# Graph network message passing, layernorm, equivariant edge convolution, second layernorm

A Trainium2 kernel in raw Bass, and a series of changes to it. Each change is traced through the code, then its result is given.

The kernel makes two passes over 98 groups of 512 edges, and each pass repeats for `n_sweeps` windows of `WIN` destination nodes, a count read at run time. In pass one `sp` loads indices, destinations and edge features into four slots, `pool` gathers source rows, `pe` multiplies, `dve` adds into `pre`, `act` applies Relu, and `pe` sums the messages into nodes through the one-hot matrices in `hot`; in slot 0, groups 4, 8 and so on to 96 obtain their source rows by a one-hot matmul instead of a gather. Pass two, where every group is gathered, works likewise with products of spherical harmonics and learned weights, and each pass is followed by a layernorm. Every engine has its own program, and only semaphores order them: `count` gives a threshold counted in groups, several semaphores are seeded by `dve` with the number of free buffers, and `windows_set` marks each new set of windows.

## The inputs

The reference program's inputs, by name, type and shape:

~~~text
x: float32 [3125, 32]
src: int32 [50000]
dst: int32 [50000]
edge_attr_16: float32 [50000, 16]
edge_attr_4: float32 [50000, 4]
edge_attr_8: float32 [50000, 8]
L0_gnn_W1m: float32 [80, 64]
L0_gnn_b1m: float32 [64]
L0_gnn_W2m: float32 [64, 32]
L0_gnn_b2m: float32 [32]
L0_gnn_W1u: float32 [64, 64]
L0_gnn_b1u: float32 [64]
L0_gnn_W2u: float32 [64, 32]
L0_gnn_b2u: float32 [32]
L1_gnn_fc_w1: float32 [8, 256]
L1_gnn_fc_w2: float32 [256, 256]
~~~

## The kernel

This version passes the check below. Parts that the changes do not touch are left out, as marked.

~~~python
from contextlib import ExitStack
import numpy as np
import concourse.bass as bass
from concourse import mybir
ALU = mybir.AluOpType
ACT = mybir.ActivationFunctionType
AX_X = mybir.AxisListType.X
F32 = mybir.dt.float32
BF16 = mybir.dt.bfloat16
I32 = mybir.dt.int32
I16 = mybir.dt.int16
P = 128
N, D = 3125, 32
E = 50000
TILES = 4
GE = TILES * P
NG = -(-E // GE)
EP = NG * GE
DEF, DEA, DES = 16, 4, 8
WIN = 32
KW = WIN + DEF
NO_DST = 1 << 20
OFF_TABLE = 3200
NB = -(-(OFF_TABLE + WIN) // P)
NT = NB * P
HB = NB // 2
DH = 64
HID = 256
MUL = 8
QUADS = P // D
QP = P // QUADS
HALF = HB * QP
NCH = NT // 2 // HALF
SLOTS = 4
LEAD = 2
ROUNDS = (NG - LEAD) // SLOTS
SPLIT = 3
KS = SPLIT * SPLIT * DES
EC = EP // 16
EPS = 1e-5
HSCALE = float(np.sqrt(2.0) / (np.sqrt(DES) * np.sqrt(HID)))
OSCALE = float(1.0 / np.sqrt(E / N))
C_S = float(np.sqrt(1.0 / 128.0)) * HSCALE * OSCALE
C_V = float(np.sqrt(3.0 / 128.0) / np.sqrt(3.0)) * HSCALE * OSCALE
C_S3 = C_S / float(np.sqrt(3.0))
MAX_SWEEPS = -(-N // WIN)
PICKER = LEAD + 2
STEPS = SLOTS - 1
assert LEAD + ROUNDS * SLOTS == NG and LEAD == NG % SLOTS == 2 and N <= OFF_TABLE and NB == 2 * HB
class Group:
    def __init__(self, p, i, c):
        self.p, self.i, self.c = p, i, c
        self.slot = c % SLOTS
    def back(self, n):
        return Group(self.p, self.i, self.c - n)
    @property
    def at(self):
        return self.i * SLOTS + self.c
    def count(self, more):
        return self.p * NG + self.i * SLOTS + (self.c + 1 + more)
    def slot_used(self):
        return self.count(SLOTS - NG % SLOTS if self.c < NG % SLOTS else 0)
    def filled(self, each):
        uses = len(range(self.slot, NG, SLOTS))
        return self.p * (uses * each) + self.i * each + (self.c // SLOTS + 1) * each
    @property
    def picks(self):
        return self.c == PICKER
    @property
    def prepares(self):
        ends = isinstance(self.i, int) and self.i == ROUNDS - 1 and self.c >= SLOTS
        return self.slot < STEPS and not ends
    @property
    def set(self):
        return self.i + self.c // SLOTS
    def piece(self, more):
        return self.p * ROUNDS * STEPS + self.set * STEPS + (self.slot + 1 + more)
    def sets(self, more):
        return self.p * ROUNDS + self.i + (self.c // SLOTS + more)
    def filled_unpicked(self, each):
        assert not self.picks
        return self.filled(each) if self.slot != PICKER % SLOTS else (self.p + 1) * each
def sweep(eng, p, step, drain):
    for c in range(LEAD):
        step(Group(p, 0, c))
    with eng.Fori(0, ROUNDS - 1) as i:
        for c in range(LEAD, LEAD + SLOTS):
            step(Group(p, i, c))
    for c in range(LEAD, LEAD + SLOTS):
        step(Group(p, ROUNDS - 1, c))
    drain(Group(p, 0, NG))
def gnn_program(nc, x_t, x_rows, src_g, src_row, dst_row, dst_tiles, ef_t, sh_tiles, es_t,
                W1m, W1m_src_by_i, b1m, W2m_t, b2m, W1u, b1u, W2u, b2u, fc_w1, fc_w2, fold_rows, out):
    with ExitStack() as ctx:
        def sb(name, shape, dt=F32):
            return ctx.enter_context(nc.sbuf_tensor(name, shape, dt))
        def sem(name):
            return ctx.enter_context(nc.semaphore(name))
        def sems(name):
            return [sem(f"{name}{s}") for s in range(SLOTS)]
        src_table = nc.dram_tensor("src_table", [NT, DH], F32).ap()
        dst_table = nc.dram_tensor("dst_table", [NT, DH], F32).ap()
        x1_table = nc.dram_tensor("x1_table", [NT, D], F32).ap()
        es_parts = nc.dram_tensor("es_parts", [SPLIT * DES, EP], BF16).ap()
        range_rows = nc.dram_tensor("range_rows", [NG, 2], I32).ap()
# ... lines 106 to 139 left out
        part_node = sb("part_node", [P, 1])
        dst_g = sb("dst_g", [NG, GE], I32)
        dst_in = sb("dst_in", [NG, GE])
        ranges = sb("ranges", [NG, 2], I32)
        range_row = sb("range_row", [1, NG, 2], I32)
        spans = sb("spans", [1, NG])
        span = sb("span", [1, 1])
        windows = sb("windows", [1, 1])
        reached = sb("reached", [1, MAX_SWEEPS])
        sweeps = sb("sweeps", [1, 1], I32)
        range_all = sb("range_all", [P, NG, 2], I32)
        base = sb("base", [P, NG])
        base_at = sb("base_at", [1, NG], I32)
        shift = sb("shift", [P, 1])
        node_of = sb("node_of", [P, NG])
        dst_l = sb("dst_l", [P, NG, TILES], I32)
        neg_rel = sb("neg_rel", [P, NG, TILES])
        es = sb("es", [P, EC])
        esp = [sb(f"esp{n}", [P, EC], BF16) for n in range(SPLIT)]
        sh = sb("sh", [P, NG * TILES, DEA])
        sh8 = sb("sh8", [P, NG * TILES, 2 * DEA])
        src_i = [sb(f"src_i{s}", [P, TILES], I32) for s in range(SLOTS)]
        src_i1 = [sb(f"src_i1{s}", [P, TILES], I32) for s in range(SLOTS)]
        dst_b = [sb(f"dst_b{s}", [P, GE], I32) for s in range(SLOTS)]
        hot_t = [sb(f"hot_t{s}", [KW, GE]) for s in range(SLOTS)]
        hot = [sb(f"hot{s}", [P, TILES, WIN]) for s in range(SLOTS)]
        d_win = [sb(f"d_win{s}", [KW, DH]) for s in range(SLOTS)]
        gat0 = [sb(f"gat0{s}", [P, TILES, DH]) for s in range(SLOTS)]
# ... lines 168 to 173 left out
        x_parts = (hid1_both[:, :, :, :].rearrange("p b c e -> p (b c e)")[:, 0:NB * SPLIT * D // 2].bitcast(BF16)
                   .rearrange("p (b s f) -> p b s f", s=SPLIT, f=D))
        away = sb("away", [P, TILES, WIN])
        feat = [sb(f"feat{b}", [P, TILES, 5 * MUL]) for b in range(2)]
        vv = sb("vv", [P, TILES, 3, MUL])
# ... lines 179 to 187 left out
        big = [ctx.enter_context(nc.psum_tensor(f"big{n}", [P, 1024], F32)) for n in range(3)]
        small = [ctx.enter_context(nc.psum_tensor(f"small{n}", [P, 512], F32)) for n in range(2)]
# ... lines 190 to 209 left out
        tab_zero, scal_feats, indices_seen, w_out_set, w1_in, std_warm = (sem(n) for n in ("tab_zero", "scal_feats", "indices_seen", "w_out_set", "w1_in", "std_warm"))
        src_in, dstb_in, pre_in, gathered0, es_landed, gathered1 = (
            sems(n) for n in ("src_in", "dstb_in", "pre_in", "gathered0", "es_landed", "gathered1"))
        src1_in = sems("src1_in")
        hot_ready, pre_mm, pre_sum, relu0, seg0, added0 = (
            sem(n) for n in ("hot_ready", "pre_mm", "pre_sum", "relu0", "seg0", "added0"))
        upd_mm, upd_w_mm, upd_w_set, upd_relu, y_mm, centred, squared, var_set, std_set, x1_set, x1_out = (
            sem(n) for n in ("upd_mm", "upd_w_mm", "upd_w_set", "upd_relu", "y_mm", "centred", "squared", "var_set", "std_set", "x1_set",
                             "x1_out"))
        hid_mm, relu1, w_mm, prods, hot1, msgs, seg1, added1 = (
            sem(n) for n in ("hid_mm", "relu1", "w_mm", "prods", "hot1", "msgs", "seg1", "added1"))
        srcb_in, pick_ready, pick_used, slot_seen, picked_set, w_src_in, x_in_nm, x_cast, x_left, rel_set = (
            sem(n) for n in ("srcb_in", "pick_ready", "pick_used", "slot_seen", "picked_set", "w_src_in", "x_in_nm",
# ... lines 223 to 229 left out
        def _(sp):
            sp.dma_start(xt1[:, :], x_t).then_inc(x_in, 16)
            sp.dma_start(dst_g[:, :], dst_row.rearrange("(g e) -> g e", g=NG)).then_inc(dst_grouped, 16)
            sp.dma_start(dst_l[:, :, :].rearrange("p g t -> p (g t)"), dst_tiles).then_inc(dst_by_tile, 16)
            sp.wait_ge(ranges_set, 2)
            sp.dma_start(range_rows, ranges[:, :]).then_inc(ranges_out, 16)
            sp.wait_ge(ranges_out, 16)
            sp.dma_start(range_row[:, :, :], range_rows.rearrange("(a g) r -> a g r", a=1)).then_inc(range_row_in, 16)
            sp.dma_start(range_all[:, :, :].rearrange("p g r -> p (g r)"),
                         range_rows.rearrange("g r -> (g r)").partition_broadcast(P)).then_inc(range_all_in, 16)
            sp.wait_ge(table_dve, 4)
            sp.dma_start(src_table.rearrange("(p b) f -> p (b f)", b=NB),
                          tables[:, 1, :, :].rearrange("p b f -> p (b f)")).then_inc(src_table_out, 16)
            sp.wait_ge(sweeps_set, 1)
            n_sweeps = sp.value_load(sweeps[0:1, 0:1], min_val=1, max_val=MAX_SWEEPS)
            def load_edges0(g):
                sp.wait_ge(pre_sum, g.slot_used())
                sp.sem_inc(slot_seen, 1)
                if not g.picks:
                    sp.dma_start(src_i[g.slot][:, :], src_g[bass.ds(g.at, 1), :, :].rearrange("a p t -> (a p) t")).then_inc(src_in[g.slot], 16)
                sp.dma_start(dst_b[g.slot][:, :],
                             dst_row[bass.ds(g.at * GE, GE)].partition_broadcast(P)).then_inc(dstb_in[g.slot], 16)
                sp.dma_start(hot_t[g.slot][WIN:KW, :], ef_t[:, bass.ds(g.at * GE, GE)]).then_inc(pre_in[g.slot], 16)
            def load_window(g):
                if g.c == 0:
                    sp.wait_ge(dst_table_out, 16)
                    sp.wait_ge(windows_set, g.p + 1)
                    sp.sem_inc(slot_seen, 1)
                first = sp.value_load(base_at[0:1, bass.ds(g.at, 1)], min_val=0, max_val=OFF_TABLE)
                sp.dma_start(d_win[g.slot][0:WIN, :], dst_table[bass.ds(first, WIN), :]).then_inc(pre_in[g.slot], 16)
            def load0(g):
                load_edges0(g)
                if g.c >= 1:
                    load_window(g.back(1))
                if g.slot == 0 and g.prepares:
                    sp.wait_ge(rel_set, g.sets(1))
                    sp.sem_inc(slot_seen, 1)
                    first = (g.at + SLOTS) * GE
                    sp.dma_start(src_b[:, :], src_row[bass.ds(first, GE)].partition_broadcast(P)).then_inc(srcb_in, 16)
            with sp.Fori(0, n_sweeps) as p:
                sweep(sp, p, load0, lambda g: load_window(g.back(1)))
            sp.dma_start(fold[:, :], fold_rows).then_inc(nodes_in, 16)
            w2_rows = fc_w2.rearrange("(c p) n -> p c n", c=2)
            sp.dma_start(w2[:, :, 0:64], w2_rows[:, :, 64:128]).then_inc(mlp1_w, 16)
            sp.dma_start(w2[:, :, 64:128], w2_rows[:, :, 0:64]).then_inc(mlp1_w, 16)
            sp.dma_start(w2[:, :, 128:256], w2_rows[:, :, 128:256]).then_inc(mlp1_w, 16)
            sp.wait_ge(w1_parts, SPLIT)
            for j in range(SPLIT):
                for i in range(SPLIT):
                    r = (j * SPLIT + i) * DES
                    sp.dma_start(w1s[r:r + DES, :], w1p[j][:, :]).then_inc(w1_stacked, 16)
            def load1(g):
                sp.wait_ge(msgs, g.slot_used())
                sp.dma_start(src_i1[g.slot][:, :], src_g[bass.ds(g.at, 1), :, :].rearrange("a p t -> (a p) t")).then_inc(src1_in[g.slot], 16)
                if g.c == 0:
                    sp.wait_ge(es_parts_out, 16 * SPLIT)
                for j in range(SPLIT):
                    sp.dma_start(es_in[g.slot][j * SPLIT * DES:(j + 1) * SPLIT * DES, :],
                                 es_parts[:, bass.ds(g.at * GE, GE)]).then_inc(es_landed[g.slot], 16)
            with sp.Fori(0, n_sweeps) as p:
                sweep(sp, p, load1, lambda g: None)
            sp.wait_ge(out_set, 1)
            full = N // NB
            sp.dma_start(out[0:full * NB, :].rearrange("(p b) f -> p (b f)", b=NB),
                         out_sb[0:full, :, :].rearrange("p b f -> p (b f)")).then_inc(out_done, 16)
            sp.dma_start(out[full * NB:N, :].rearrange("(a b) f -> a (b f)", a=1),
                         out_sb[full:full + 1, 0:N - full * NB, :].rearrange("p b f -> p (b f)")).then_inc(out_done, 16)
            sp.wait_ge(out_done, 32)
        @block.gpsimd
        def _(pool):
            pool.iota(iota_i[:, :], [[1, P]], base=0, channel_multiplier=0).then_inc(iotas, 1)
            pool.iota(part_i[:, :], [[0, 1]], base=0, channel_multiplier=1).then_inc(iotas, 1)
            pool.wait_ge(iotas, 2)
            for n, rows in enumerate((w_upd[DH:P - D, :], upd_in[0:P - D, :], sums1[:, :])):
                pool.memset(rows, 0.0).then_inc(cleared, 1)
                pool.wait_ge(cleared, n + 1)
            for d in d_win:
                pool.dma_start(d[WIN:KW, :], W1m[2 * D:2 * D + DEF, :]).then_inc(ef_w, 16)
            for n in range(QUADS):
                pool.dma_start(w_src[n * D:(n + 1) * D, :], W1m_src_by_i).then_inc(w_src_in, 16)
            pool.wait_ge(sweeps_set, 1)
            n_sweeps = pool.value_load(sweeps[0:1, 0:1], min_val=1, max_val=MAX_SWEEPS)
            pool.wait_ge(src_table_out, 16)
            def gather0(g):
                if g.picks:
                    return
                pool.wait_ge(src_in[g.slot], g.filled_unpicked(16))
                pool.sem_inc(indices_seen, 1)
                for t in range(TILES):
                    pool.indirect_dma_start(
                        out=gat0[g.slot][:, t, :], out_offset=None, in_=src_table,
                        in_offset=bass.IndirectOffsetOnAxis(ap=src_i[g.slot][:, t:t + 1], axis=0),
                    ).then_inc(gathered0[g.slot], 16)
            with pool.Fori(0, n_sweeps) as p:
                sweep(pool, p, gather0, lambda g: None)
            pool.wait_ge(x1_out, 16)
            def gather1(g):
                pool.wait_ge(src1_in[g.slot], g.filled(16))
                pool.sem_inc(indices_seen, 1)
                for t in range(TILES):
                    pool.indirect_dma_start(
                        out=gat1[g.slot][:, t, :], out_offset=None, in_=x1_table,
                        in_offset=bass.IndirectOffsetOnAxis(ap=src_i1[g.slot][:, t:t + 1], axis=0),
                    ).then_inc(gathered1[g.slot], 16)
            with pool.Fori(0, n_sweeps) as p:
                sweep(pool, p, gather1, lambda g: None)
        @block.tensor
        def _(pe):
# ... lines 338 to 341 left out
            for k, (h, f) in enumerate(table_parts):
                for q in range(QUADS):
                    mm = pe.matmul(banks[k][q * QP:(q + 1) * QP, 0:HALF], w_tab[:, f * D:(f + 1) * D],
                                   xt_by_b[:, h * HB:(h + 1) * HB, q * QP:(q + 1) * QP], start=True, stop=True)
                mm.then_inc(table_ps, 1)
            pe.wait_ge(upd_w, 16 * 9)
# ... lines 348 to 356 left out
            def pre_products(g):
                pe.wait_ge(pre_in[g.slot], g.filled(32))
                pe.wait_ge(hot_ready, g.count(0))
                pe.wait_ge(pre_sum, g.count(SLOTS - 2))
                for t in range(TILES):
                    pre_t = pre_ps[g.slot % 2][:, t * DH:(t + 1) * DH]
                    mm = pe.matmul(pre_t, hot_t[g.slot][:, t * P:(t + 1) * P], d_win[g.slot][:, :], start=True,
                                   stop=not g.picks)
                    if g.picks:
                        if t == 0:
                            pe.wait_ge(picked_set, g.sets(1))
                        mm = pe.matmul(pre_t, picked_t[:, t * P:(t + 1) * P], w_src[:, :], start=False, stop=True)
                mm.then_inc(pre_mm, 1)
            def pick_rows(g):
                pe.wait_ge(pick_ready, g.piece(0))
                if g.slot == 0:
                    pe.wait_ge(picked_set, g.sets(1))
                for b in step_blocks[g.slot]:
                    for n in range(SPLIT):
                        k = b * SPLIT + n
                        q = k % QUADS
                        mm = pe.matmul(banks[0][q * D:(q + 1) * D, :], x_parts[:, b, n, :], pick[:, b, :],
                                       start=k < QUADS, stop=k + QUADS >= NB * SPLIT)
                mm.then_inc(pick_used, 1)
            def sum0(g):
                pe.wait_ge(relu0, g.count(0))
                pe.wait_ge(hot0, g.count(1))
                pe.wait_ge(added0, g.count(0))
                for t in range(TILES):
                    mm = pe.matmul(small[g.slot % 2][0:DH + 1, 0:WIN], hid[g.slot % 2][:, t, :], hot[g.slot][:, t, :],
                                   start=t == 0, stop=t == TILES - 1)
                mm.then_inc(seg0, 1)
            def step0(g):
                if g.c >= 2:
                    sum0(g.back(2))
                pre_products(g)
                if g.c >= 1 and g.back(1).prepares:
                    pick_rows(g.back(1))
            def drain0(g):
                sum0(g.back(2))
                sum0(g.back(1))
            with pe.Fori(0, n_sweeps) as p:
                sweep(pe, p, step0, drain0)
            pe.wait_ge(added0, n_sweeps * NG + 2)
            pe.wait_ge(nodes_in, 32)
            pe.wait_ge(cleared, 3)
# ... lines 403 to 418 left out
            def hidden1(g):
                pe.wait_ge(es_landed[g.slot], g.filled(16 * SPLIT))
                pe.wait_ge(relu1, g.count(0))
                for c in range(2):
                    mm = pe.matmul(hid_ps[:, c * GE:(c + 1) * GE], w1s[:, c * P:(c + 1) * P], es_in[g.slot][:, :],
                                   start=True, stop=True)
                mm.then_inc(hid_mm, 1)
            def weights1(g):
                pe.wait_ge(relu1, g.count(1))
                pe.wait_ge(prods, g.count(0))
                for t in range(TILES):
                    for c in range(2):
                        mm = pe.matmul(w_ps[g.slot % 2][:, t, :], hid1[g.slot % 2][:, c, t * P:(t + 1) * P],
                                       w2[:, c, :], start=c == 0, stop=c == 1)
                mm.then_inc(w_mm, 1)
            def sum1(g):
                pe.wait_ge(msgs, g.count(SLOTS))
                pe.wait_ge(hot1, g.count(1))
                pe.wait_ge(added1, g.count(0))
                for t in range(TILES):
                    mm = pe.matmul(small[g.slot % 2][t % 2 * 2 * D:(t % 2 + 1) * 2 * D, 0:WIN], msg[g.slot % 2][:, t, :],
                                   hot[g.slot][:, t, :], start=t < 2, stop=t >= 2)
                mm.then_inc(seg1, 1)
            def step1(g):
                hidden1(g)
                if g.c >= 1:
                    weights1(g.back(1))
                if g.c >= 2:
                    sum1(g.back(2))
            def drain1(g):
                weights1(g.back(1))
                sum1(g.back(2))
                sum1(g.back(1))
            with pe.Fori(0, n_sweeps) as p:
                sweep(pe, p, step1, drain1)
            pe.wait_ge(added1, n_sweeps * NG + 2)
            sums_by_b = sums1[:, :].rearrange("k (p b) -> k b p", b=NB)
            for h in range(2):
                for q in range(QUADS):
                    mm = pe.matmul(banks[h][q * QP:(q + 1) * QP, 0:HALF], fold[:, :],
                                   sums_by_b[:, h * HB:(h + 1) * HB, q * QP:(q + 1) * QP], start=True, stop=True)
                mm.then_inc(fold_mm, 1)
        @block.scalar
        def _(act):
# ... lines 463 to 476 left out
            def split_x(n):
                if n:
                    act.wait_ge(x_left, n)
                act.activation(x_parts[:, :, n, :], (x_rest if n else x_nm)[:, :, :], ACT.Copy).then_inc(x_cast, 1)
            def split_es(n):
                for k, cols in enumerate(es_chunks):
                    if n:
                        act.wait_ge(es_rest, (n - 1) * len(es_chunks) + k + 1)
                    act.activation(esp[n][:, cols], es[:, cols], ACT.Copy).then_inc(es_cast, 1)
# ... lines 486 to 499 left out
            act.wait_ge(sweeps_set, 1)
            n_sweeps = act.value_load(sweeps[0:1, 0:1], min_val=1, max_val=MAX_SWEEPS)
            def relu_0(g):
                act.wait_ge(pre_sum, g.count(SLOTS))
                act.wait_ge(seg0, g.count(0))
                act.activation(hid[g.slot % 2][:, :, 0:DH], pre[g.slot % 2][:, :, :], ACT.Relu).then_inc(relu0, 1)
            def one_hots(g, made, ready):
                act.wait_ge(ready, g.count(0))
                for t in range(TILES):
                    last = act.activation(away[:, t, :], iota[:, 0:WIN], ACT.Square,
                                          bias=neg_rel[:, bass.ds(g.at, 1), t:t + 1].rearrange("p a b -> p (a b)"))
                last.then_inc(made, 1)
                act.wait_ge(made, g.count(0))
                act.activation(hot[g.slot][:, :, :], away[:, :, :], ACT.Relu, scale=-1.0, bias=1.0).then_inc(ready, 1)
            def step0(g):
                if g.c < LEAD:
                    act.wait_ge(seg0, g.count(0))
                one_hots(g, hot_away0, hot0)
                if g.c == PICKER - 1:
                    act.wait_ge(pick_used, g.back(1).piece(STEPS))
                    act.wait_ge(pre_mm, g.count(PICKER - g.c - SLOTS))
                    act.activation(picked_t[:, :], banks[0], ACT.Copy).then_inc(picked_set, 1)
                relu_0(g)
            with act.Fori(0, n_sweeps) as p:
                act.wait_ge(windows_set, p + 1)
                sweep(act, p, step0, lambda g: None)
            act.wait_ge(es_cast, SPLIT * len(es_chunks))
            for n in range(SPLIT):
                act.dma_start(es_parts[n * DES:(n + 1) * DES, :].rearrange("f (c e) -> (f c) e", e=EC),
                              esp[n][:, :]).then_inc(es_parts_out, 16)
            act.dma_start(sh[:, :, :].rearrange("p t k -> p (t k)"), sh_tiles).then_inc(sh_loaded, 16)
            for c in range(NCH):
# ... lines 532 to 535 left out
            def norm_parts(turn):
                for h in range(2):
                    half = slice(h * HB, (h + 1) * HB)
                    act.wait_ge(centred, 2 * turn + h + 1)
                    act.activation(y[:, half, :], yy[:, half, :], ACT.Square).then_inc(squared, 1)
                for h in range(2):
                    half = slice(h * HB, (h + 1) * HB)
                    act.wait_ge(var_set, 2 * turn + h + 1)
                    act.activation(std[:, half], squares[:, half], ACT.Sqrt, scale=1.0 / D,
                                   bias=eps[:, :]).then_inc(std_set, 1)
            norm_parts(0)
            act.wait_ge(x1_set, 1)
            act.dma_start(x1_table.rearrange("(p b) f -> p (b f)", b=NB),
                          x1[:, :, :].rearrange("p b f -> p (b f)")).then_inc(x1_out, 16)
            act.wait_ge(sh_loaded, 16)
            act.activation(sh8[:, :, 0:1], sh[:, :, 0:1], ACT.Copy, scale=C_S).then_inc(sh_scaled, 1)
            act.activation(sh8[:, :, 1:DEA], sh[:, :, 1:DEA], ACT.Copy, scale=C_S3).then_inc(sh_scaled, 1)
            act.activation(sh8[:, :, DEA:2 * DEA], sh[:, :, :], ACT.Copy, scale=C_V).then_inc(sh_scaled, 1)
            def relu_1(g):
                act.wait_ge(hid_mm, g.count(0))
                act.wait_ge(w_mm, g.count(0))
                act.activation(hid1[g.slot % 2][:, :, :].rearrange("p c e -> p (c e)"), hid_ps[:, :],
                               ACT.Relu).then_inc(relu1, 1)
            def hot_1(g):
                act.wait_ge(seg1, g.slot_used())
                one_hots(g, hot_away, hot1)
            def scale_1(g):
                act.wait_ge(gathered1[g.slot], g.filled(16 * TILES))
                act.wait_ge(prods, g.count(0))
                for t in range(TILES):
                    last = act.activation(feat[g.slot % 2][:, t, MUL:5 * MUL], gat1[g.slot][:, t, :], ACT.Copy,
                                          scale=sh8[:, bass.ds(g.at * TILES + t, 1), 0:1].rearrange("p a b -> p (a b)"))
                last.then_inc(scaled_feats, 1)
            def step1(g):
                relu_1(g)
                hot_1(g)
                scale_1(g)
            with act.Fori(0, n_sweeps) as p:
                act.wait_ge(windows_set, n_sweeps + p + 2)
                sweep(act, p, step1, lambda g: None)
            norm_parts(1)
        @block.vector
        def _(dve):
            done = [0]
            def link(ins):
                done[0] += 1
                ins.then_inc(dve_chain, 1)
                dve.wait_ge(dve_chain, done[0])
            for s, n in ((pre_sum, SLOTS), (added0, 2), (seg0, 2), (relu1, 1), (prods, 2), (msgs, SLOTS),
                         (added1, 2), (w_mm, 2), (seg1, SLOTS), (hot1, 1), (pick_used, STEPS), (picked_set, 1), (rel_set, 1), (hot0, 1)):
                dve.sem_inc(s, n)
            link(dve.memset(w_tab[D:D + 1, DH:2 * DH], 0.0))
# ... lines 588 to 603 left out
            def evacuate(k):
                h, f = table_parts[k]
                dve.wait_ge(table_ps, k + 1)
                nc.vector.transpose(tables[:, f // 2, h * HB:(h + 1) * HB, f % 2 * D:(f % 2 + 1) * D],
                                    banks[k][:, 0:HALF].rearrange("p (b f) -> p b f", f=D)).then_inc(table_dve, 1)
            for k in range(4):
# ... lines 610 to 612 left out
            link(dve.tensor_reduce(span[:, :], spans[:, :], AX_X, ALU.max))
            link(dve.tensor_scalar(reached[:, :], iota[0:1, 0:MAX_SWEEPS], float(WIN), span[:, 0:1], ALU.mult, ALU.is_le))
            link(dve.tensor_reduce(windows[:, :], reached[:, :], AX_X, ALU.add))
            dve.tensor_copy(sweeps[:, :], windows[:, :]).then_inc(sweeps_set, 1)
            dve.wait_ge(range_all_in, 16)
            dve.wait_ge(dst_by_tile, 16)
            def set_windows(sweep_no):
                if not isinstance(sweep_no, int):
                    dve.wait_ge(shifted, sweep_no)
                dve.tensor_scalar(base[:, :], range_all[:, :, 0], shift[:, 0:1], None, ALU.add).then_inc(window_base, 1)
                dve.wait_ge(window_base, sweep_no + 1)
                dve.tensor_scalar(node_of[:, :], base[:, :], part[:, 0:1], None, ALU.add)
                dve.tensor_scalar(base_at[:, :], base[0:1, :], float(OFF_TABLE), None, ALU.min)
                first = base[:, :, None].to_broadcast([P, NG, TILES])
                dve.tensor_tensor(neg_rel[:, :, :], first, dst_l[:, :, :], ALU.subtract).then_inc(windows_set, 1)
                dve.wait_ge(windows_set, sweep_no + 1)
                dve.tensor_scalar(shift[:, :], shift[:, :], float(WIN), None, ALU.add).then_inc(shifted, 1)
            set_windows(0)
            for k in range(4, 8):
# ... lines 632 to 634 left out
            for n in range(SPLIT - 1):
# ... lines 636 to 638 left out
                dve.wait_ge(x_cast, n + 1)
                dve.tensor_tensor(x_rest[:, :, :], (x_rest if n else x_nm)[:, :, :], x_parts[:, :, n, :],
                                  ALU.subtract).then_inc(x_left, 1)
            dve.wait_ge(upd_w, 16 * 9)
# ... lines 643 to 647 left out
            def pick_hots(g):
                if g.slot == 0:
                    dve.wait_ge(srcb_in, g.sets(1) * 16)
                    dve.tensor_scalar(src_rel[:, :], src_b[:, :], part_node[:, 0:1], None, ALU.subtract).then_inc(rel_set, 1)
                    dve.wait_ge(rel_set, g.sets(2))
                dve.wait_ge(pick_used, g.piece(0))
                for b in step_blocks[g.slot]:
                    last = dve.tensor_scalar(pick[:, b, :], src_rel[:, :], float(b), None, ALU.is_equal)
                last.then_inc(pick_ready, 1)
            def one_hots(g):
                dve.wait_ge(dstb_in[g.slot], g.filled(16))
                dve.tensor_scalar(hot_t[g.slot][0:WIN, :], dst_b[g.slot][0:WIN, :], node_of[0:WIN, bass.ds(g.at, 1)], None,
                                  ALU.is_equal).then_inc(hot_ready, 1)
            def sum_pre(g):
                dve.wait_ge(pre_mm, g.count(0))
                into = pre[g.slot % 2][:, :, :].rearrange("p t f -> p (t f)")
                if g.picks:
                    dve.tensor_copy(into, pre_ps[g.slot % 2]).then_inc(pre_sum, 1)
                else:
                    dve.wait_ge(gathered0[g.slot], g.filled_unpicked(16 * TILES))
                    dve.tensor_tensor(into, pre_ps[g.slot % 2], gat0[g.slot][:, :, :].rearrange("p t f -> p (t f)"),
                                      ALU.add).then_inc(pre_sum, 1)
            def add_to_nodes(g, first, acc, rows, summed, credit, added):
                dve.wait_ge(summed, g.count(credit))
                dve.wait_ge(added, g.count(1))
                there = acc[0:rows, bass.ds(first, WIN)]
                dve.tensor_tensor(there, there, small[g.slot % 2][0:rows, 0:WIN], ALU.add).then_inc(added, 1)
            def add0(g):
                first = dve.value_load(base_at[0:1, bass.ds(g.at, 1)], min_val=0, max_val=OFF_TABLE)
                add_to_nodes(g, first, upd_in, DH + 1, seg0, 2, added0)
            def step0(g):
                one_hots(g)
                if g.c >= 1:
                    sum_pre(g.back(1))
                if g.prepares:
                    pick_hots(g)
                if g.c >= 2:
                    add0(g.back(2))
            def drain0(g):
                add0(g.back(2))
                sum_pre(g.back(1))
                add0(g.back(1))
            def next0(g):
                drain0(g)
                set_windows(g.p + 1)
            with dve.Fori(0, n_sweeps) as p:
                sweep(dve, p, step0, next0)
            def centre(rows):
                link(dve.tensor_reduce(total[:, :], rows[:, :, :], AX_X, ALU.add))
                link(dve.scalar_tensor_tensor(out=x_cen[:, :, :], in0=total[:, :, None].to_broadcast([P, NB, D]),
                                              scalar=-1.0 / D, in1=rows[:, :, :], op0=ALU.mult, op1=ALU.add))
            def layernorm(src, src_ready, turn, normed):
                halves = [slice(h * HB, (h + 1) * HB) for h in range(2)]
                for h, half in enumerate(halves):
                    dve.wait_ge(src_ready, h + 1)
# ... lines 703 to 707 left out
                for h, half in enumerate(halves):
                    dve.wait_ge(std_set, 2 * turn + h + 1)
                    link(dve.reciprocal(rstd[:, half], std[:, half]))
                    last = normed(half, rstd[:, half])
                return last
            def to_x1(half, r):
                return dve.tensor_tensor(x1[:, half, :], yy[:, half, :], r[:, :, None].to_broadcast([P, HB, D]), ALU.mult)
            dve.wait_ge(nodes_in, 32)
            link(dve.tensor_tensor(x_nm[:, :, :], x_nm[:, :, :], b_out[:, None, :].to_broadcast([P, NB, D]), ALU.add))
# ... lines 717 to 723 left out
            def times_v2(g):
                dve.wait_ge(vec_sums, g.count(0))
                m = msg[g.slot % 2]
                h = sh8[:, bass.ds(g.at * TILES, TILES), DEA + 1:2 * DEA]
                dve.tensor_tensor(m[:, :, 5 * MUL:8 * MUL].rearrange("p t (i w) -> p t i w", i=3),
                                  m[:, :, None, MUL:2 * MUL].to_broadcast([P, TILES, 3, MUL]),
                                  h[:, :, :, None].to_broadcast([P, TILES, 3, MUL]), ALU.mult).then_inc(msgs, 1)
            def step1(g):
                f, m, w, rows = feat[g.slot % 2], msg[g.slot % 2], w_ps[g.slot % 2], gat1[g.slot]
                v2 = sh8[:, bass.ds(g.at * TILES, TILES), 1:DEA]
                if g.c >= 2:
                    first = dve.value_load(base_at[0:1, bass.ds(g.back(2).at, 1)], min_val=0, max_val=OFF_TABLE)
                dve.wait_ge(gathered1[g.slot], g.filled(16 * TILES))
                dve.tensor_tensor(vv[:, :, :, :], rows[:, :, MUL:D].rearrange("p t (i u) -> p t i u", i=3),
                                  v2[:, :, :, None].to_broadcast([P, TILES, 3, MUL]), ALU.mult).then_inc(vec_feats, 1)
# ... lines 739 to 765 left out
            def drain1(g):
                times_v2(g.back(1))
                for n in (2, 1):
                    first = dve.value_load(base_at[0:1, bass.ds(g.back(n).at, 1)], min_val=0, max_val=OFF_TABLE)
                    add_to_nodes(g.back(n), first, sums1, P, seg1, SLOTS, added1)
                set_windows(n_sweeps + g.p + 2)
            with dve.Fori(0, n_sweeps) as p:
                sweep(dve, p, step1, drain1)
            def to_out(half, r):
                dve.tensor_tensor(out_sb[:, half, 0:MUL], yy[:, half, 0:MUL], r[:, :, None].to_broadcast([P, HB, MUL]),
                                  ALU.mult)
                return dve.tensor_tensor(out_sb[:, half, MUL:D].rearrange("p b (u i) -> p b i u", i=3),
                                         yy[:, half, MUL:D].rearrange("p b (i u) -> p b i u", i=3),
                                         r[:, :, None, None].to_broadcast([P, HB, 3, MUL]), ALU.mult)
            layernorm(banks, fold_mm, 1, to_out).then_inc(out_set, 1)
def kernel(x, src, dst, edge_attr_16, edge_attr_4, edge_attr_8, L0_gnn_W1m, L0_gnn_b1m, L0_gnn_W2m, L0_gnn_b2m,
# ... lines 782 to 784 left out
    def padded(a, rows, fill=0):
        a = np.asarray(a)
        full = np.full((rows,) + a.shape[1:], fill, a.dtype)
        full[:a.shape[0]] = a
        return full
# ... lines 790 to 816 left out
    ins = {n: nc.dram_tensor(f"in_{n}", a.shape, mybir.dt.from_np(a.dtype), kind="ExternalInput").ap()
           for n, a in arrays.items()}
    out = nc.dram_tensor("out_x", (N, D), F32, kind="ExternalOutput").ap()
# ... lines 820 to 823 left out
~~~

## The check

Each version is built for the chip and then run in the instruction-level simulator with its race detector on. The run must end, and the outputs must be finite and agree with the reference within bounds. A version can fail by a data race (a PSUM bank conflict among them), a semaphore race, a deadlock, NaN or inf, wrong values, a read of memory that it has not written, or a refusal by the build. The simulator fills memory that was never written with NaN and refuses most reads of bytes that still belong to an earlier tile.

## Change 1, to the kernel above

~~~diff
--- before.py
+++ after.py
@@ -557,7 +557,7 @@
                 act.activation(hid1[g.slot % 2][:, :, :].rearrange("p c e -> p (c e)"), hid_ps[:, :],
                                ACT.Relu).then_inc(relu1, 1)
             def hot_1(g):
-                act.wait_ge(seg1, g.slot_used())
+                act.wait_ge(seg1, g.count(0))
                 one_hots(g, hot_away, hot1)
             def scale_1(g):
                 act.wait_ge(gathered1[g.slot], g.filled(16 * TILES))
~~~

The change makes `hot_1` wait for `seg1` at `g.count(0)` for every group, where the first two groups of a sweep waited for two more. Two things are to be checked: whether `sum1` has finished reading `hot[0]` and `hot[1]` for a sweep's last two groups before the next sweep's `one_hots` rewrites them, and whether `sum0`'s last reads of `hot` precede the first `hot_1` writes.

`sum1` reads `hot[g.slot]`, and its last matmul increments `seg1`; matmuls complete in program order, as the Trainium skill's page "TensorE: Matmul & The Clock Gate" states. `dve` seeds `seg1` with 4. At group 0 of sweep 1 `g.count(0)` is 99, so the line itself covers 95 sums, groups 0 to 94. However, `act` enters each sweep through `act.wait_ge(windows_set, n_sweeps + p + 2)`. `drain1` supplies that value with `set_windows(n_sweeps + g.p + 2)`, behind `add_to_nodes` for group 97, which waits for `seg1` at 98 + 4. All 98 sums are then complete, so `hot[0]` and `hot[1]` are free.

In the first sweep the seed lets `hot_1` through at once. `step1` calls `relu_1(g)` before `hot_1(g)`, and that waits for `hid_mm` at 1, which is not seeded. `hidden1` gives the increment after `pe.wait_ge(added0, n_sweeps * NG + 2)`. `added0` is seeded with 2, so every `add0` has run, each behind a `seg0` wait for its own group's `sum0`. The last reads by `sum0` precede the first `hot_1` write.

Verdict: it passes the check.

Result: the version passed the check.

## Change 2, on top of change 1

~~~diff
--- before.py
+++ after.py
@@ -46,7 +46,7 @@
 MAX_SWEEPS = -(-N // WIN)
 PICKER = LEAD + 2
 STEPS = SLOTS - 1
-assert LEAD + ROUNDS * SLOTS == NG and LEAD == NG % SLOTS == 2 and N <= OFF_TABLE and NB == 2 * HB
+assert LEAD + ROUNDS * SLOTS == NG and N <= OFF_TABLE and NB == 2 * HB
 class Group:
     def __init__(self, p, i, c):
         self.p, self.i, self.c = p, i, c
@@ -58,8 +58,6 @@
         return self.i * SLOTS + self.c
     def count(self, more):
         return self.p * NG + self.i * SLOTS + (self.c + 1 + more)
-    def slot_used(self):
-        return self.count(SLOTS - NG % SLOTS if self.c < NG % SLOTS else 0)
     def filled(self, each):
         uses = len(range(self.slot, NG, SLOTS))
         return self.p * (uses * each) + self.i * each + (self.c // SLOTS + 1) * each
@@ -77,9 +75,11 @@
         return self.p * ROUNDS * STEPS + self.set * STEPS + (self.slot + 1 + more)
     def sets(self, more):
         return self.p * ROUNDS + self.i + (self.c // SLOTS + more)
-    def filled_unpicked(self, each):
+    def gathered(self):
         assert not self.picks
-        return self.filled(each) if self.slot != PICKER % SLOTS else (self.p + 1) * each
+        if self.slot != PICKER % SLOTS:
+            return self.filled(16 * TILES)
+        return (self.p + 1) * (16 * TILES)
 def sweep(eng, p, step, drain):
     for c in range(LEAD):
         step(Group(p, 0, c))
@@ -243,10 +243,9 @@
             sp.wait_ge(sweeps_set, 1)
             n_sweeps = sp.value_load(sweeps[0:1, 0:1], min_val=1, max_val=MAX_SWEEPS)
             def load_edges0(g):
-                sp.wait_ge(pre_sum, g.slot_used())
+                sp.wait_ge(pre_sum, g.count(0))
                 sp.sem_inc(slot_seen, 1)
-                if not g.picks:
-                    sp.dma_start(src_i[g.slot][:, :], src_g[bass.ds(g.at, 1), :, :].rearrange("a p t -> (a p) t")).then_inc(src_in[g.slot], 16)
+                sp.dma_start(src_i[g.slot][:, :], src_g[bass.ds(g.at, 1), :, :].rearrange("a p t -> (a p) t")).then_inc(src_in[g.slot], 16)
                 sp.dma_start(dst_b[g.slot][:, :],
                              dst_row[bass.ds(g.at * GE, GE)].partition_broadcast(P)).then_inc(dstb_in[g.slot], 16)
                 sp.dma_start(hot_t[g.slot][WIN:KW, :], ef_t[:, bass.ds(g.at * GE, GE)]).then_inc(pre_in[g.slot], 16)
@@ -279,7 +278,7 @@
                     r = (j * SPLIT + i) * DES
                     sp.dma_start(w1s[r:r + DES, :], w1p[j][:, :]).then_inc(w1_stacked, 16)
             def load1(g):
-                sp.wait_ge(msgs, g.slot_used())
+                sp.wait_ge(msgs, g.count(0))
                 sp.dma_start(src_i1[g.slot][:, :], src_g[bass.ds(g.at, 1), :, :].rearrange("a p t -> (a p) t")).then_inc(src1_in[g.slot], 16)
                 if g.c == 0:
                     sp.wait_ge(es_parts_out, 16 * SPLIT)
@@ -313,7 +312,7 @@
             def gather0(g):
                 if g.picks:
                     return
-                pool.wait_ge(src_in[g.slot], g.filled_unpicked(16))
+                pool.wait_ge(src_in[g.slot], g.filled(16))
                 pool.sem_inc(indices_seen, 1)
                 for t in range(TILES):
                     pool.indirect_dma_start(
@@ -512,8 +511,6 @@
                 act.wait_ge(made, g.count(0))
                 act.activation(hot[g.slot][:, :, :], away[:, :, :], ACT.Relu, scale=-1.0, bias=1.0).then_inc(ready, 1)
             def step0(g):
-                if g.c < LEAD:
-                    act.wait_ge(seg0, g.count(0))
                 one_hots(g, hot_away0, hot0)
                 if g.c == PICKER - 1:
                     act.wait_ge(pick_used, g.back(1).piece(STEPS))
@@ -664,7 +661,7 @@
                 if g.picks:
                     dve.tensor_copy(into, pre_ps[g.slot % 2]).then_inc(pre_sum, 1)
                 else:
-                    dve.wait_ge(gathered0[g.slot], g.filled_unpicked(16 * TILES))
+                    dve.wait_ge(gathered0[g.slot], g.gathered())
                     dve.tensor_tensor(into, pre_ps[g.slot % 2], gat0[g.slot][:, :, :].rearrange("p t f -> p (t f)"),
                                       ALU.add).then_inc(pre_sum, 1)
             def add_to_nodes(g, first, acc, rows, summed, credit, added):
~~~

The change replaces `slot_used()` by `count(0)`, loads `src_i` for picked groups too, makes `gather0` count those loads, and removes a `seg0` wait from the scalar `step0`. Two things are to be checked: whether successive loads into `src_i[0]` are ordered against each other and `gather0`, and whether `hot_t` and `dst_b` are fully read before the next sweep's first two `load_edges0` calls overwrite them.

`PICKER` is 4, so slot 0 serves group 0 and the picked groups 4 to 96, and `load_edges0` now fills `src_i[0]` for all 25. Group 96's load brings `src_in[0]` to 25 × 16 = 400, and `gather0` returns before waiting for it. A `span` of 32 or more brings a second sweep; 98 windows of 32 barely cover 3125 nodes.

At group 0 of sweep 1 `g.count(0)` is 99, and `pre_sum` is seeded with 4, so 95 sums suffice, ending with group 94. `dve` makes that sum in group 95's `step0`, before `one_hots` of group 96 waits on `dstb_in[0]`. The `windows_set` wait in `load_window` comes only after group 1's edge loads. Both loads can therefore be writing `src_i[0]` together, and the Trainium skill's page "DMA: Bandwidth & Descriptors" lets a later write finish first.

`dst_b[0]` and `hot_t[0]` have the same gap, since group 96's `one_hots` and `pre_products` are equally uncovered. Their loads stand after `src_i` in `load_edges0`, and `load1`'s lowered `msgs` wait comes after this loop.

Verdict: it fails with a data race.

Result: the version failed with a data race.

~~~text
RaceCondition: Single-core race (core 0)
WRITE(src_i0) without proper synchronization with prior op WRITE(src_i0) that updates src_in0 to 400, but this WRITE only waited on src_in0 >= 384. Both are SDMA packets (numbered per (queue, engine) ring, over the whole run, in the order their producers registered them): prior is packets on HWDGE queue of SP (qSPDynamicHW) engines 0,1,2,3,4,5,6,7,8,9,10,11,12,13,14,15 (#414 on engine 0); current is packets on HWDGE queue of SP (qSPDynamicHW) engines 0,1,2,3,4,5,6,7,8,9,10,11,12,13,14,15 (#423 on engine 0): same ring (engine 0), but no packet from #414 up to (not including) #423 carries DMB or [cut]
[cut]
~~~

## Change 3, to the kernel above

~~~diff
--- before.py
+++ after.py
@@ -512,8 +512,6 @@
                 act.wait_ge(made, g.count(0))
                 act.activation(hot[g.slot][:, :, :], away[:, :, :], ACT.Relu, scale=-1.0, bias=1.0).then_inc(ready, 1)
             def step0(g):
-                if g.c < LEAD:
-                    act.wait_ge(seg0, g.count(0))
                 one_hots(g, hot_away0, hot0)
                 if g.c == PICKER - 1:
                     act.wait_ge(pick_used, g.back(1).piece(STEPS))
~~~

The change removes the scalar `step0`'s wait on `seg0` ahead of `one_hots` for a sweep's first `LEAD` groups. Two things are to be checked: whether `sum0` has finished reading `hot[0]` and `hot[1]` for a sweep's last two groups before the next sweep's `one_hots` rewrites them, and whether each later `one_hots` in a sweep follows the `sum0` that last read its `hot` slot.

`sum0` reads `hot[g.slot]`, and its last matmul increments `seg0`, which is seeded with 2. Groups 96 and 97 are the last users of `hot[0]` and `hot[1]`. In `drain0`, `add0(g.back(1))` is group 97 and waits for `seg0` at `g.count(2)`, which is 98 + 2 in sweep 0; less the seed, all 98 sums are complete. Only then does `next0` call `set_windows(g.p + 1)`, whose increment brings `windows_set` to 2. `act` starts sweep 1 with `act.wait_ge(windows_set, p + 1)`, also 2, ahead of its first `one_hots`. Both slots have been read, and sweep 0 has no earlier reader.

Within a sweep, group n reuses the slot of group n - 4. The `act` step before it ends in `relu_0` of group n - 1, which waits for `seg0` at `g.count(0)`, that is n in sweep 0. Less the seed, n - 2 sums are complete, groups 0 to n - 3, which include n - 4. `act` runs its queue in order, so `one_hots` follows. Groups 2 and 3 reuse slots of groups 94 and 95, which the `windows_set` wait covers.

Verdict: it passes the check.

Result: the version passed the check.
